# A change to a kernel

A Trainium2 kernel in Tile. Each change is traced through the code before it is run; then its result is given, and at the end why.

## The inputs

From the reference program:

~~~python
kernel_name = 'mk_xattn_ffn_d4_seqx_r8_414ad1'
~~~

The reference program's inputs, by name, type and shape:

~~~text
x: float32 [4, 256, 256]
ctx_1024: float32 [4, 512, 128]
mask_BxS2_bf1: bool [4, 512]
L0_xattn_Wq: float32 [256, 256]
L0_xattn_bq: float32 [256]
L0_xattn_Wk: float32 [128, 256]
L0_xattn_bk: float32 [256]
L0_xattn_Wv: float32 [128, 256]
L0_xattn_bv: float32 [256]
L0_xattn_Wkv_dca: float32 [128, 512]
L0_xattn_bkv_dca: float32 [512]
L0_xattn_qn_w: float32 [16]
L0_xattn_qn_b: float32 [16]
L0_xattn_kn_w: float32 [16]
L0_xattn_kn_b: float32 [16]
L0_xattn_kn_dca_w: float32 [16]
L0_xattn_kn_dca_b: float32 [16]
L0_xattn_Wo: float32 [256, 256]
L0_xattn_bo: float32 [256]
L0_ffn_A: float32 [64, 16, 256]
L0_ffn_B: float32 [64, 256, 16]
L0_ffn_W: float32 [256, 256]
L0_ffn_bias: float32 [256]
L1_xattn_Wq: float32 [256, 2048]
L1_xattn_Wk: float32 [128, 1024]
L1_xattn_Wv: float32 [128, 1024]
L1_xattn_Wo: float32 [2048, 256]
L1_ffn_gate_weight: float32 [8, 256]
L1_ffn_w_gate: float32 [8, 176, 256]
L1_ffn_w_up: float32 [8, 176, 256]
L1_ffn_w_down: float32 [8, 256, 176]
L1_ffn_sw_gate: float32 [352, 256]
L1_ffn_sw_up: float32 [352, 256]
L1_ffn_sw_down: float32 [256, 352]
L2_xattn_Wq: float32 [256, 2048]
L2_xattn_Wk: float32 [128, 1024]
L2_xattn_Wv: float32 [128, 1024]
L2_xattn_Wo: float32 [2048, 256]
L2_ffn_Wg: float32 [2, 256]
L2_ffn_W0a: float32 [512, 256]
L2_ffn_b0a: float32 [512]
L2_ffn_W0b: float32 [256, 512]
L2_ffn_b0b: float32 [256]
L2_ffn_W1a: float32 [512, 256]
L2_ffn_b1a: float32 [512]
L2_ffn_W1b: float32 [256, 512]
L2_ffn_b1b: float32 [256]
L3_xattn_Wq: float32 [256, 2048]
L3_xattn_Wk: float32 [128, 1024]
L3_xattn_Wv: float32 [128, 1024]
L3_xattn_Wo: float32 [2048, 256]
L3_ffn_W_r: float32 [256, 1]
L3_ffn_b_r: float32 [1]
L3_ffn_W1: float32 [256, 1024]
L3_ffn_b1: float32 [1024]
L3_ffn_W2: float32 [1024, 256]
L3_ffn_b2: float32 [256]
L3_ffn_position_ids: int32 [4, 512]
L3_ffn_cache_position: int32 [512]
~~~

## The kernel

This version passes the check below. Parts that the changes do not touch are left out, as marked.

~~~python
import math
from contextlib import ExitStack
import concourse.bass as bass
import concourse.tile as tile
from concourse import mybir
from concourse.masks import make_identity
from concourse._compat import with_exitstack
F32 = mybir.dt.float32
U8 = mybir.dt.uint8
I32 = mybir.dt.int32
AF = mybir.ActivationFunctionType
ALU = mybir.AluOpType
AX = mybir.AxisListType
PSUM = bass.MemoryType.PSUM
P = 128
B, S, D = 4, 256, 256
NC = S // P
# ... lines 18 to 27 left out
MOST = 20
# ... lines 29 to 37 left out
def general_path(ctx: ExitStack, tc: tile.TileContext, t, out: bass.AP):
    nc = tc.nc
    const = ctx.enter_context(tc.tile_pool(name="g_const", bufs=1))
# ... lines 41 to 43 left out
    psum = ctx.enter_context(tc.tile_pool(name="g_psum", bufs=2, space=PSUM))
    def bank(tag, shape, name):
        return psum.tile(shape, F32, tag=tag, name=name, bufs={"s": 3, "o": 1}.get(tag, 2))
    x_sb = []
# ... lines 48 to 99 left out
        after = layernorm(0, f"{name}_0")
# ... lines 101 to 138 left out
    with ExitStack() as c0:
        l0 = c0.enter_context(tc.tile_pool(name="g_l0", bufs=1))
# ... lines 141 to 324 left out
    with tc.tile_pool(name="g_maskp", bufs=1) as mp:
# ... lines 326 to 330 left out
    def attention(L, m_sb, n_sb):
        with tc.tile_pool(name=f"g_att{L}", bufs=2) as ap:
            for b, xnT in normalised(f"a{L}"):
                outs = []
# ... lines 335 to 398 left out
    with tc.tile_pool(name="g_f0", bufs=2) as fp:
# ... lines 400 to 469 left out
    with tc.tile_pool(name="g_f1", bufs=2) as fp:
# ... lines 471 to 562 left out
    with tc.tile_pool(name="g_f2", bufs=2) as fp:
# ... lines 564 to 629 left out
    slots = late.tile([P, KSEL], F32, tag="slots", name="slots")
    nc.gpsimd.iota(
        slots, pattern=[[1, KSEL]], base=1, channel_multiplier=0, allow_small_or_imprecise_dtypes=True
    )
    attention(3, *mn)
    with tc.tile_pool(name="g_f3", bufs=1) as fp:
        xns = []
        pw = bank("mm", [P, S], "pw")
        for b in range(B):
            keep = fp.tile([P, NC, D], F32, tag=f"xn{b}", name=f"xn3_{b}")
            xn, xnT = layernorm(b, f"f3_{b}", keep=keep)
            xns.append(xn)
# ... lines 642 to 733 left out
        for b in range(B):
            i, r0 = b // 2, KSEL * (b % 2)
            res = fp.tile([P, NC, D], F32, tag="res", name=f"res{b}", bufs=2)
            for c in range(NC):
# ... lines 738 to 745 left out
                nc.vector.scalar_tensor_tensor(
                    res[:, c, :], xns[b][:, c, :], left_out[:, c, b : b + 1], x_sb[b][:, c, :],
# ... lines 748 to 754 left out
def bounded_path(ctx: ExitStack, tc: tile.TileContext, t, out: bass.AP, over):
    nc = tc.nc
    const = ctx.enter_context(tc.tile_pool(name="const", bufs=1))
    small = ctx.enter_context(tc.tile_pool(name="small", bufs=4))
    lnp = ctx.enter_context(tc.tile_pool(name="lnp", bufs=2))
# ... lines 760 to 766 stand in the diff
            return banks["ring"].tile(shape, F32, tag=tag, name=name, bufs={"o": 2, "ring": 6}[tag])
        return banks["psum"].tile(shape, F32, tag=tag, name=name, bufs={"s": 4, "mm": 2}.get(tag, 1))
    x_sb = [const.tile([P, NC, D], F32, tag=f"x{b}", name=f"x_sb{b}") for b in range(B)]
    c_sb = const.tile([P, B, NK, DC], F32, tag="c_sb", name="c_sb")
    def load_x(b):
        nc.sync.dma_start(x_sb[b], t["x"][b].rearrange("(p c) d -> p c d", c=NC))
    def load_c(b):
        (nc.sync if b else nc.scalar).dma_start(c_sb[:, b], t["ctx"][b].rearrange("(k p) c -> p k c", p=P))
    def load_fw(tag, shape, parts, name, pool=None, wait=False):
        w = (pool or fwp).tile(shape, F32, tag=tag, name=name)
        for dst, src in parts(w):
            if wait:
                waiting.append((dst, src))
# ... lines 780 to 782 left out
    waiting = []
# ... lines 784 to 788 left out
    def load_waiting(n=1):
        for dst, src in waiting[:n]:
            behind(nc.sync.dma_start(dst, src), done["head"])
        del waiting[:n]
# ... lines 793 to 804 left out
    class Norm:
        def __init__(self, b, name):
# ... lines 807 to 811 left out
            for c in range(NC):
                nc.vector.bn_stats(st[:, c, :], x_sb[b][:, c, :])
# ... lines 814 to 816 left out
        def tokens(self, keep=None):
            xn = keep if keep is not None else lnp.tile([P, NC, D], F32, tag="xn", name=f"xn_{self.name}")
            for c in range(NC):
                nc.vector.tensor_scalar(
                    xn[:, c, :], x_sb[self.b][:, c, :], self.mv[:, c, 0:1], self.rstd[:, c : c + 1],
                    ALU.subtract, ALU.mult,
                )
            return xn
# ... lines 825 to 834 left out
    def layernorm(b, name, keep=None):
        xn = Norm(b, name).tokens(keep)
        return xn, layernorm_T(xn, name)
    def normalised(name):
        after = layernorm(0, f"{name}_0")
# ... lines 840 to 845 left out
    def load_raw(L, i, after=None, tiles=None):
        wq, wk, wv, wo = (t[f"L{L}_{n}"] for n in ("wqT", "wkT", "wvT", "wo"))
        h0, g0 = 4 * i, 2 * i
        if tiles is None:
            tiles = [
                rawp.tile(shape, F32, tag=f"{n}_t", name=f"{n}_{L}_{i}")
                for n, shape in (("wq", [P, 4, D]), ("wk", [P, 2, DC]), ("wv", [P, 2, DC]), ("wo", [P, 4, D]))
            ]
        wq_t, wk_t, wv_t, wo_t = tiles
        for dst, src, a, z in ((wq_t, wq, h0, 4), (wk_t, wk, g0, 2), (wv_t, wv, g0, 2), (wo_t, wo, h0, 4)):
            dma = nc.sync.dma_start(dst, src[a * P : (a + z) * P, :].rearrange("(h e) d -> e h d", e=P))
            if after:
                behind(dma, after)
        raws[L, i] = wq_t, wk_t, wv_t, wo_t
    def folding(L, m_sb, n_sb):
        for i in range(4):
            h0 = 4 * i
            if (L, i) not in raws:
                load_raw(L, i)
            wq_t, wk_t, wv_t, wo_t = raws.pop((L, i))
            for g in range(2):
# ... lines 867 to 884 left out
                pn = bank("mm" if "ring" in banks else "os"[g], [P, 2, D], f"pn_{L}_{i}_{g}")
# ... lines 886 to 897 left out
        for _ in folding(L, *mn):
            pass
        return mn
    done = {}
# ... lines 902 to 905 left out
    with tc.manual_schedule(engines={E.PE, E.Activation, E.DVE, E.Pool}):
        c0 = ExitStack()
        l0 = c0.enter_context(tc.tile_pool(name="l0", bufs=1, side="right"))
# ... lines 909 to 1052 left out
        def project_v(b, later=None):
            for k0 in range(0, NK + 1, 2):
# ... lines 1055 to 1058 left out
                def kept(k0=k0, pv=pv):
# ... lines 1060 to 1106 left out
        cols = l0.tile([P, 4, 2], F32, tag="cols", name="cols")
        def columns_of_norms():
            wide = [P, 3, 2, HD0]
# ... lines 1110 to 1151 left out
        def transposed(b, c0, wait=False):
# ... lines 1153 to 1172 left out
            else:
                k0 = (c0 - NC) * P
                dst, src = kT[:, :, k0 : k0 + 2 * P], pt.rearrange("p c q t -> p q c t")
                wide = dst.rearrange("p q (c t) -> p q c t", c=2)
# ... lines 1177 to 1213 left out
        def quotient(b, hg, po, oT):
# ... lines 1215 to 1222 left out
            nc.vector.transpose(
                z.rearrange("p f (i x) -> p f i x", i=2), rz[:, :, :, None].to_broadcast([P, NB0, 2, HD0])
# ... lines 1225 to 1231 left out
        def output0(b, chunks=range(NC)):
            for c in chunks:
# ... lines 1234 to 1244 left out
                nc.gpsimd.tensor_tensor(x_sb[b][:, c, :], x_sb[b][:, c, :], y_sb, ALU.add)
# ... lines 1246 to 1249 left out
        class Arrows:
# ... lines 1251 to 1272 left out
            def routes(self):
# ... lines 1274 to 1285 left out
                route_b = route[:, :, None].to_broadcast([P, NA, RA])
# ... lines 1287 to 1289 left out
                nc.gpsimd.tensor_tensor(sq, route_b, v[:, None, :].to_broadcast([P, NA, RA]), ALU.mult)
            def turned(self):
# ... lines 1292 to 1300 left out
            def output(self):
# ... lines 1302 to 1311 left out
                nc.gpsimd.tensor_tensor(x_sb[b][:, c, :], x_sb[b][:, c, :], ys, ALU.add)
        warm(9)
        context_T(0)
        norm = Norm(0, "a0_0")
        last_context(0)
        mq = head_sums(by_head(wq0))
        xn = norm.tokens()
# ... lines 1319 to 1343 left out
        sc0.sum(NC, NC + 2)
        ones_of_values()
        sc0.root_aside(0, NC)
        last_context(1)
        sc0.sum(NC + 2, NQK)
# ... lines 1349 to 1355 stand in the diff
        sc0.scaled(NC, NC + 2)
        transposed(0, 2)
# ... lines 1358 to 1365 stand in the diff
        def ahead(b, i):
            n = b + 1
            if n < B:
                if i == (3 if n == 1 else 5):
                    scale[n].root()
                    scale[n].scaled()
                elif i == 7 and n > 1:
                    transposed(n, 4)
        def between(b, i):
            n = b + 1
            if n == 1:
# ... lines 1377 to 1382 left out
                elif i == 1:
# ... lines 1384 to 1386 left out
                elif i == 2:
                    scale[n].sum()
                    scale[n].power()
                elif i == 5:
                    transposed(n, 0)
                    transposed(n, 2)
                elif i == 6:
                    transposed(n, 4)
            elif n < B:
# ... lines 1396 to 1399 left out
                elif i == 1:
                    project_q(n)()
                elif i == 2:
# ... lines 1403 to 1406 left out
                elif i == 3:
                    project_v(n)
                    scale[n].sum()
                elif i == 4:
                    scale[n].power()
                elif i == 6:
# ... lines 1413 to 1421 stand in the diff
                output0(b - 1, (i - i0,))
            if b == 1:
                if i == 0:
                    bias_rows()
                elif i == 1:
                    bias_columns()
                elif i == 2:
                    output_bias()
            if b == B - 1:
# ... lines 1431 to 1434 left out
                elif i == 1:
# ... lines 1436 to 1440 left out
                elif i == 2:
                    score_bound()
                elif i == 3:
# ... lines 1444 to 1448 left out
            if b == B - 1:
                if i in (0, 2, 6):
                    norms["f", i // 2] = Norm(min(i // 2, 2), f"f0_{min(i // 2, 2)}")
                if i in (1, 3, 7):
                    xns["f", i // 2] = norms["f", i // 2].tokens()
# ... lines 1454 to 1461 left out
        before = None
# ... lines 1463 to 1486 left out
        arrows[0].turned()
        arrows[0].output()
        output0(B - 1)
        c0.close()
        late = ctx.enter_context(tc.tile_pool(name="late", bufs=1))
        mnp = ctx.enter_context(tc.tile_pool(name="mnp", bufs=1))
        raw1 = first.enter_context(ExitStack())
        rawp = raw1.enter_context(tc.tile_pool(name="raw1", bufs=2))
# ... lines 1495 to 1500 left out
        for n in range(B * NC):
            if n + 2 < B * NC:
                arrows[n + 2].routes()
            if n:
                arrows[n].turned()
            if n % NC == 0:
                if n + 3 < B * NC:
                    arrows[n + 3] = Arrows(n + 3)
# ... lines 1509 to 1514 stand in the diff
                k = n // NC + 2
                if k < B:
                    xnTs["f", k] = layernorm_T(xns["f", k + (k == 2)], f"f0_{k}")
                if n == 7:
                    first_xnT = layernorm_T(xn1, "a1_0")
                    next(fold)
                arrows[n].output()
                for _ in range((0, 0, 1, 1, 2, 2, 1, 0)[n]):
                    next(fold)
                if n + 3 < B * NC:
                    arrows[n + 3] = Arrows(n + 3)
# ... lines 1526 to 1533 stand in the diff
                xns["f", 3] = norm.tokens()
            if 2 <= n < 2 + B:
                b = n - 2
                c2 = w0.tile([P, NK, DC], F32, tag="z0", name=f"c2_{b}")
                for k in range(NK):
                    nc.scalar.activation(
                        c2[:, k], c_sb[:, b, k], AF.Square, accum_out=csq[:, b * NK + k : b * NK + k + 1]
# ... lines 1541 to 1548 stand in the diff
        bm = small.tile([P, 1], F32, tag="bm", name="bm")
        nc.vector.tensor_reduce(bm[:1], pb[:1, :], AX.X, ALU.max)
        yield
        pc = bank("mm", [P, P], "pbc")
        nc.tensor.transpose(pc[: B * NK, :], csq, ident)
# ... lines 1554 to 1564 left out
    NB = S // 32 * 2
    def attention(L, m_sb, n_sb, first_xnT=None, after=None, at_end=None, chunk=None, within=None):
        with tc.tile_pool(name=f"att{L}", bufs=2) as ap:
            xnTs, xns, xxs, norms, qTs, pqs, outs, sums = {}, {}, {}, {}, {}, {}, {}, {}
# ... lines 1569 to 1572 left out
            def s_sums(eng, a11, a12, a21, a22, s1, s2, s4):
                eng.tensor_tensor(s1, a21, a22, ALU.add)
                eng.tensor_tensor(s2, s1, a11, ALU.subtract)
                eng.tensor_tensor(s4, a12, s2, ALU.subtract)
                eng.tensor_tensor(a21, a11, a21, ALU.subtract)
            def t_sums(eng, b11, b12, b21, b22, t1, t2, t4, t3=None):
                eng.tensor_tensor(t1, b12, b11, ALU.subtract)
                eng.tensor_tensor(t2, b22, t1, ALU.subtract)
                eng.tensor_tensor(t4, b21, t2, ALU.subtract)
                eng.tensor_tensor(b12 if t3 is None else t3, b22, b12, ALU.subtract)
# ... lines 1583 to 1619 left out
            def seven(of, u, tag="mm", between=None):
                ps = []
                for n, which in (("a", (1, 6, 7, 5)), ("b", (2, 3, 4))):
# ... lines 1623 to 1625 left out
                    for k, pair in enumerate(of):
                        for at, i in enumerate(which):
                            lhsT, rhs = pair[i]
# ... lines 1629 to 1632 left out
                    ps.append(p)
                return ps
            def four(w, pa, pb):
# ... lines 1636 to 1638 left out
                nc.vector.tensor_tensor(w[:, 1::2, :], w[:, 1:3, :], pa[:, 3:4, :].to_broadcast([P, 2, P]), ALU.add)
# ... lines 1640 to 1647 left out
            def heads(b, hp):
                u = f"{L}_{b}_{hp}"
                pT = ap.tile([P, NK, 2 * S], F32, tag="pT", name=f"pT{u}")
                qT = qTs.pop((b, hp)).rearrange("p i s -> p (i s)")
# ... lines 1652 to 1665 left out
                done["head"] = nc.scalar.copy(raw, po).ins
                outs[b, hp] = raw
                half = ap.tile([P, 2, 2 * S], F32, tag="half", name=f"half{u}", bufs=1 if L == 1 else 2)
                if (b, hp) == units[-1]:
                    nc.gpsimd.tensor_tensor(half[:, 0], pT[:, 0], pT[:, 1], ALU.add)
                    return half, pT
                nc.gpsimd.tensor_tensor(half, pT[:, 0:2], pT[:, 2:4], ALU.add)
                return half, None
            def summed(b, hp, half, pT):
                u = f"{L}_{b}_{hp}"
                if pT is not None:
                    nc.vector.tensor_tensor(half[:, 1], pT[:, 2], pT[:, 3], ALU.add)
                part = half[:, 0]
                nc.vector.tensor_tensor(part, half[:, 0], half[:, 1], ALU.add)
                turned = ap.tile([P, NB, 32], F32, tag="turned", name=f"turned{u}")
                nc.vector.transpose(turned.rearrange("p f i -> p (f i)"), part)
                if hp % 4 == 0:
                    sums[b, hp // 4] = ap.tile([P, 4, NB], F32, tag="sums", name=f"sums{u}")
                nc.vector.tensor_reduce(sums[b, hp // 4][:, hp % 4, :], turned, AX.X, ALU.add)
            oxs, rzs = {}, {}
            def quotients(b, quarter):
                u = f"{L}_{b}_{quarter}"
                pz = bank("t", [P, 4, NB], f"pz{u}")
                nc.tensor.matmul(
                    pz.rearrange("p i f -> p (i f)"),
                    lhsT=quad,
                    rhs=sums.pop((b, quarter)).rearrange("p i f -> p (i f)"),
                    start=True,
                    stop=True,
                )
                rz = rzs[b, quarter] = ap.tile([P, 4, NB], F32, tag="rz", name=f"rz{u}")
                nc.vector.tensor_scalar(rz, pz, 1.0e-37, None, ALU.max)
                nc.vector.reciprocal(rz, rz)
            def divided(b, hp, eng):
# ... lines 1700 to 1705 stand in the diff
            class Output:
                def __init__(self, b, quarter):
                    self.b, self.u = b, f"{L}_{b}_{quarter}"
                    self.of = [
                        products(
                            o_blocks(outs.pop((b, hp))), [oxs[b, hp][:, i, :] for i in range(3)],
# ... lines 1712 to 1717 left out
                def add(self):
                    w = ap.tile([P, 4, P], F32, tag="qT", name=f"w{self.u}", bufs=3)
                    four(w, *self.ps)
                    x = x_sb[self.b].rearrange("p c (e d) -> p (c e) d", d=P)
                    nc.vector.tensor_tensor(x, x, w, ALU.add)
            def last_output(b, chunk=None):
                for c in range(NC):
                    py = bank("s", [P, D], f"py{L}_{c}")
                    for hp in range(H // 4, H // 2):
                        for j in range(2):
                            nc.tensor.matmul(
                                py,
                                lhsT=outs[b, hp][:, j * S + c * P : j * S + (c + 1) * P],
                                rhs=n_sb[:, 2 * hp + j, :],
                                start=(hp == H // 4 and j == 0),
                                stop=(hp == H // 2 - 1 and j == 1),
                            )
                    nc.vector.tensor_tensor(x_sb[b][:, c, :], x_sb[b][:, c, :], py, ALU.add)
                    if chunk:
# ... lines 1737 to 1742 stand in the diff
                        norms[b + 1] = Norm(b + 1, f"a{L}_{b + 1}")
                    elif hp == 3:
                        xns[b + 1] = norms[b + 1].tokens()
                if n == 0:
                    first_queries(1)
                    x_sums(0)
                elif n + 1 < len(units):
# ... lines 1750 to 1756 left out
                if n:
                    summed(*units[n - 1], *half)
# ... lines 1759 to 1764 left out
                half = heads(b, hp)
                if prev and i == 0:
                    quotients(*last)
                if prev and i in (1, 2):
                    for k in (2 * i - 2, 2 * i - 1):
                        divided(last[0], h0 + k, nc.gpsimd)
# ... lines 1771 to 1777 left out
                    if last != (B - 1, 0):
                        out.products()
                        out.add()
                if after:
# ... lines 1782 to 1789 stand in the diff
            last_output(B - 1, chunk)
    NMOST = (B * S * 2 + NE * (P - 1)) // P
    NBLK = MOST
    N8 = B * NC
    FR = NE * FE
    FL = FE - P
    f1s = ExitStack()
    fx = f1s.enter_context(tc.tile_pool(name="f1x", bufs=1))
# ... lines 1798 to 1800 left out
    waiting.append((gw, t["F1_gwT"].rearrange("(d p) e -> p d e", p=P)))
# ... lines 1802 to 1845 left out
    dram = f1s.enter_context(tc.tile_pool(name="f1d", bufs=1, space=bass.MemoryType.DRAM))
    xd = dram.tile([B * S, D], F32, tag="xd", name="xd")
    yd = dram.tile([NBLK * P, D], F32, tag="yd", name="yd")
# ... lines 1849 to 1853 left out
    begins = counted("begins", [P, NBLK + 1], [[P, NBLK + 1]])
# ... lines 1855 to 1875 left out
    def chosen(b):
# ... lines 1877 to 1888 left out
        def wide(a):
            return a[:, :, None].to_broadcast([P, NC, NE])
# ... lines 1891 to 1894 left out
        nc.vector.tensor_tensor(lg, pl, wide(mx), ALU.subtract)
# ... lines 1896 to 1901 left out
        nc.vector.tensor_tensor(sc[:, :, :NE], sc[:, :, :NE], wide(sm), ALU.mult)
# ... lines 1903 to 1916 left out
        nc.vector.tensor_tensor(cw[:, cs, :], cw[:, cs, :], wide(den), ALU.mult)
    ahead1 = {}
    def beside1(b, hp):
        if b == 0:
            load_waiting(2)
        if b > 0:
            if hp == 3:
                ahead1[b] = Norm(b - 1, f"f1_{b - 1}")
            elif hp == 4:
                ahead1[b] = ahead1[b].tokens()
            elif hp == 5:
                turned1(b - 1, ahead1[b])
            elif hp == 6:
# ... lines 1930 to 1932 left out
    with tc.manual_schedule(engines={E.PE, E.Activation, E.DVE, E.Pool}):
        back = ExitStack()
        backp = back.enter_context(tc.tile_pool(name="back", bufs=4, side="right"))
        with tc.tile_pool(name="f1", bufs=2) as fp:
# ... lines 1937 to 1943 left out
            class Shared:
# ... lines 1945 to 1965 left out
                def down(self, c):
                    py = self.py[c] = bank("mm", [P, D], f"pysh{self.b}_{c}")
                    for k in range(NS + 1):
                        m = min(P, FS - k * P)
                        nc.tensor.matmul(
                            py, lhsT=self.gT[:m, k, c * P : (c + 1) * P], rhs=wds[:m, k, :],
                            start=(k == 0), stop=(k == NS),
                        )
# ... lines 1974 to 1995 left out
                slot = tile8("slot", [P, N8, NE])
# ... lines 1997 to 2018 left out
            def lists():
                sl, ws = state["sl"], state["ws"]
                wide = [P, 2, N8, NBLK + 1]
# ... lines 2022 to 2041 left out
            def listed(units, beside):
# ... lines 2043 to 2045 left out
                for n in units:
                    if n in beside:
                        shared[beside[n][0]].gate([beside[n][1]])
                    i, c = divmod(n, N8)
                    at = lp.tile([P, P], F32, tag="at", name=f"at{n}", bufs=6)
# ... lines 2051 to 2054 left out
            def indices():
                who = tile8("who", [P, NBLK], I32, fp)
                nc.vector.tensor_copy(who, state["plist"][:, 0, :])
                wslot = tile8("wslot", [P, NBLK], F32, fp)
                nc.vector.tensor_copy(wslot, state["plist"][:, 1, :])
                where = backp.tile([P, 2, N8], I32, tag="where", name="where", bufs=1)
                nc.vector.tensor_scalar(where, state["sl"], float(NBLK * P - 1), None, ALU.min)
                ge = tile8("eb", [1, NBLK, NE - 1])
                nc.vector.scalar_tensor_tensor(
                    ge, state["bb"][:1, None, 1:].to_broadcast([1, NBLK, NE - 1]), float(P),
                    begins[:1, :NBLK, None].to_broadcast([1, NBLK, NE - 1]), ALU.mult, ALU.is_le,
                )
                ebf = tile8("ebf", [1, NBLK])
                nc.vector.tensor_reduce(ebf, ge, AX.X, ALU.add)
                ebi = tile8("ebi", [1, NBLK], I32, fp)
# ... lines 2070 to 2072 left out
                nc.vector.scalar_tensor_tensor(within, used, float(NBLK), within, ALU.is_le, ALU.mult)
                state.update(who=who, wslot=wslot, where=where, ebi=ebi)
            class Block:
# ... lines 2076 to 2083 left out
                def turn_in(self):
                    pt = bank("to"[self.j % 2], [P, ND, P], f"pxg{self.j}")
                    for d in range(ND):
                        nc.tensor.transpose(pt[:, d, :], self.xg[:, d * P : (d + 1) * P], ident)
                    self.xgT = fp.tile([P, ND, P], F32, tag="xgT", name=f"xgT{self.j}", bufs=3)
                    nc.scalar.copy(self.xgT, pt)
                def weights(self):
                    j = self.j
                    self.e = nc.values_load(
                        state["ebi"][0:1, j : j + 1], engines=[E.PE, E.DVE], min_val=0, max_val=NE - 1,
                        skip_runtime_bounds_check_because="a sum of NE - 1 comparisons",
                    )
                    self.w = fp.tile([P, ND, FQ], F32, tag="we", name=f"we{j}")
                    nc.vector.tensor_copy(self.w[:, :, None, :], wr1[:, :, bass.ds(self.e, 1), :])
                    self.rows = slice(64 * (j % 2), 64 * (j % 2) + FL)
# ... lines 2099 to 2129 left out
                def store(self):
                    j = self.j
                    yr = fp.tile([P, D], F32, tag="yr", name=f"yr{j}", bufs=3)
                    done["slots"] = nc.scalar.activation(
# ... lines 2134 to 2136 left out
            class Back:
# ... lines 2138 to 2145 left out
                def add(self):
                    xc = x_sb[self.b][:, self.c, :]
                    for i in range(2):
                        nc.vector.tensor_tensor(xc, xc, self.y[:, i, :], ALU.add)
            shared = [Shared(b) for b in range(2)]
            norm = Norm(B - 1, f"f1_{B - 1}")
            shared[0].up([0, 1])
            xn = norm.tokens()
            shared[0].gate([0, 1])
            shared[0].up([2])
            turned1(B - 1, xn)
            shared[0].gate([2])
            shared[1].up([0])
            chosen(B - 1)
            shared[0].down(0)
            shared[0].down(1)
            shared[1].up([1])
            shared[1].gate([0])
            shared[0].add(0)
            shared[0].add(1)
            ranks()
            shared[1].up([2])
            shared.append(Shared(2))
            shared[2].up([0, 1])
            lists()
            listed(range(2 * N8), {4: (1, 1), 8: (1, 2), 12: (2, 0)})
            shared[1].down(0)
            indices()
            shared[1].add(0)
            listing.close()
            rawp = later.enter_context(tc.tile_pool(name="raw2", bufs=3))
            blocks = [Block(j) for j in range(NBLK)]
            for j in range(4):
                blocks[j].gather()
            shared[1].down(1)
            shared[2].gate([1])
            shared[2].up([2])
            shared[1].add(1)
            blocks[0].weights()
            shared.append(Shared(3))
            shared[3].up([0])
            shared[2].gate([2])
            shared[2].down(0)
# ... lines 2189 to 2197 stand in the diff
                    if j >= 0:
                        blocks[j + 2].weights()
                    blocks[j + 2].turn_in()
                if 0 <= j + 1 < NBLK:
                    blocks[j + 1].rise()
                if j == NBLK - 1:
                    shared[3].up([1, 2])
                if 0 <= j < NBLK:
                    blocks[j].fall()
                    if j % 2 == 0 and j + 1 < NBLK:
                        blocks[j + 1].other_rows()
                    if j % 2 or j == NBLK - 1:
                        pair = blocks[j - j % 2 : j + 1]
                        for one in pair:
                            one.last_rows()
                        for one in pair:
                            one.store()
                if j == 1:
                    mn = folded(2)
                    load_raw(
                        2, 0, done["slots"],
                        (mn[1][:, 8:12, :], mn[0][:, 1, 12:14, :], mn[0][:, 1, 14:16, :], mn[1][:, 12:16, :]),
                    )
                if j in (5, 9, 13):
                    load_raw(2, j // 4, done["slots"])
            fold = folding(2, *mn)
            backs = {}
            shared[3].gate([1, 2])
# ... lines 2226 to 2235 stand in the diff
                if n == 3:
                    norm = Norm(0, "a2_0")
                if n == 4:
                    xn = norm.tokens()
                if n in (4, 6):
# ... lines 2241 to 2244 left out
            later.close()
    f1s.close()
# ... lines 2247 to 2251 left out
    FK = F2 // P
    FA = ND * F2 + FK
    fwp = ctx.enter_context(tc.tile_pool(name="fwp", bufs=1))
# ... lines 2255 to 2279 left out
    for e in range(2):
        waiting.append((b2b[:, e, :], t[f"F2_b{e}b"].partition_broadcast(P)))
    f2s, f2r = ExitStack(), ExitStack()
    f2x = f2s.enter_context(tc.tile_pool(name="f2x", bufs=1))
    wg2 = f2x.tile([P, D, 2], F32, tag="wg2", name="wg2")
    waiting.append((wg2.rearrange("p d e -> p (d e)"), t["F2_wgT"].rearrange("d e -> (d e)").partition_broadcast(P)))
    dram2 = ctx.enter_context(tc.tile_pool(name="f2d", bufs=1, space=bass.MemoryType.DRAM))
# ... lines 2287 to 2330 left out
        slot, d = make("slot", [P, n]), make("d", [P, n])
# ... lines 2332 to 2344 left out
        at, to = tile2("at", [P, NBLK2]), tile2("to", [P, NBLK2])
# ... lines 2346 to 2349 left out
        state2.update(at=at, to=to, few=few)
# ... lines 2351 to 2362 left out
        nc.vector.tensor_scalar(sel, state2["at"][:, 3 : 3 + n], state2["rank"][1], None, ALU.is_ge)
# ... lines 2364 to 2368 left out
    def lanes2(c0, c1, make):
        n = c1 - c0
        slot = state2["rank"][0]
        wide = [P, n, NBLK2]
        ge, lt = make("ge", wide), make("lt", wide)
        nblk, ln = make("nblk", [P, n]), make("ln", [P, n])
        for w, at in ((ge, state2["at"]), (lt, state2["to"])):
# ... lines 2376 to 2380 left out
        state2.update(one=ge, end=lt, lane=ln)
    def places2(c0, c1, make, place):
        n = c1 - c0
        ge, lt, ln = state2["one"], state2["end"], state2["lane"]
        wide = [P, n, NBLK2]
# ... lines 2386 to 2389 left out
        for i, at in enumerate(ats):
# ... lines 2391 to 2395 left out
    def rows2(c0, c1, make):
        one, n = state2["one"], c1 - c0
# ... lines 2398 to 2411 left out
        some, who = tile2("some", [P, NBLK2]), tile2("who", [P, NBLK2], I32)
        nc.vector.tensor_copy(who, pl)
        nc.vector.tensor_copy(some, pl)
        state2.update(some=some, who=who)
# ... lines 2416 to 2418 left out
        nc.vector.tensor_tensor(every, pl, state2["some"], ALU.add)
        nc.vector.tensor_copy(who, every)
        state2.update(who=who)
    class Block2:
# ... lines 2423 to 2430 left out
        def turn_in(self):
            pt = bank("to"[(self.i + self.i // 5) % 2], [P, ND, P], f"pxg2_{self.i}")
            for d in range(ND):
                nc.tensor.transpose(pt[:, d, :], self.xg[:, d * P : (d + 1) * P], ident)
            self.xgT = state2["pool"].tile([P, ND, P], F32, tag="xgT", name=f"xgT2_{self.i}", bufs=3)
            nc.scalar.copy(self.xgT, pt)
        def weights(self, fp):
            if self.i < len(known2):
                e = known2[self.i]
                self.wa, self.wb, self.bb = w2a[:, e], w2b[:, e], b2b[:, e : e + 1, :]
                return
            self.none, self.some, ebi = state2["expert"][self.i]
            self.e = nc.values_load(
                ebi, engines=[E.DVE, E.Activation], min_val=0, max_val=1,
                skip_runtime_bounds_check_because="the outcome of a comparison",
            )
            self.wa = fp.tile([P, FA], F32, tag="wa", name=f"wa2_{self.i}", bufs=2)
            nc.vector.tensor_copy(self.wa[:, None, :], w2a[:, bass.ds(self.e, 1), :])
            self.bb = b2b[:, bass.ds(self.e, 1), :]
# ... lines 2450 to 2453 left out
        def rise(self):
# ... lines 2455 to 2462 left out
            nc.vector.tensor_tensor(
                self.z, ph, self.wa[:, ND * F2 :, None].to_broadcast([P, FK, P]), ALU.add
# ... lines 2465 to 2476 left out
        def fall(self, fp):
# ... lines 2478 to 2483 left out
            done["slots2"] = nc.vector.tensor_tensor(y[:, None, :], py[:, None, :], self.bb, ALU.add).ins
            nc.sync.dma_start(yd2[self.i * P : (self.i + 1) * P, :], y)
    class Back2:
# ... lines 2487 to 2493 left out
        def add(self):
            xc = x_sb[self.b][:, self.c, :]
            nc.vector.tensor_tensor(xc, xc, self.y, ALU.add)
    blocks2 = [Block2(i) for i in range(NBLK2)]
# ... lines 2498 to 2500 left out
    def beside2(b, hp):
        at = 8 * b + hp
# ... lines 2503 to 2505 left out
        if at in rows_from:
# ... lines 2507 to 2509 left out
        if at == 16:
            back.close()
            state2["pool"] = f2r.enter_context(tc.tile_pool(name="f2r", bufs=1, side="right"))
        if b == 0:
            load_waiting(1 if hp < 4 else 5)
        if b > 0:
            if hp == 3:
                ahead2[b] = Norm(b - 1, f"f2_{b - 1}")
            elif hp == 4:
                routed2(b - 1, ahead2[b].tokens())
        if b == B - 1:
# ... lines 2521 to 2524 left out
            elif hp == 6:
# ... lines 2526 to 2529 left out
            elif hp == 7:
                for i in range(2):
                    blocks2[i].gather()
# ... lines 2533 to 2539 left out
    def end2():
        blocks2[2].gather()
        nc.scalar.preload_act_table_set("gelu_and_others")
        for i in range(2):
            blocks2[i].turn_in()
            blocks2[3 + i].gather()
        blocks2[0].weights(None)
    def chunk2(c):
        if c == 0:
            blocks2[0].rise()
            blocks2[0].active(lambda n: token_tile("xn", "hb2_0"))
    with tc.manual_schedule(engines={E.PE, E.Activation, E.DVE, E.Pool}):
        attention(2, *mn, first_xnT=first_xnT, after=beside2, at_end=end2, chunk=chunk2, within=within2)
        with tc.tile_pool(name="f2", bufs=2) as fp, tc.tile_pool(name="raw3", bufs=4) as rawp:
# ... lines 2554 to 2556 left out
            def rise2(i):
                blocks2[i].rise()
                blocks2[i].active(lambda n: fp.tile([P, FK, P], F32, tag=n, name=f"{n}_{i}"))
                blocks2[i].others(fp)
# ... lines 2561 to 2563 left out
            norm = Norm(lastb, f"f2_{lastb}")
            for i in range(1, 4):
                blocks2[i].weights(fp)
            blocks2[2].turn_in()
            rise2(1)
            routed2(lastb, norm.tokens())
            blocks2[0].fall(fp)
            load_raw(3, 0, done["slots2"])
            blocks2[3].turn_in()
# ... lines 2573 to 2579 stand in the diff
            blocks2[4].turn_in()
            rise2(3)
            blocks2[2].fall(fp)
            last_lists2(tile2l)
            for i in range(5, 8):
                blocks2[i].gather()
            experts2(tile2l)
            rows2(N6, N8, tile2l)
            rise2(4)
            blocks2[4].either()
            blocks2[3].fall(fp)
            blocks2[5].weights(fp)
            next(fold)
# ... lines 2593 to 2606 stand in the diff
                if i + 1 < NBLK2:
                    rise2(i + 1)
                    if i + 2 < NBLK2:
                        blocks2[i + 2].weights(fp)
                    blocks2[i + 1].either()
                if i == 5 or i + 1 == NBLK2:
                    if i + 1 == NBLK2:
# ... lines 2614 to 2621 stand in the diff
                if i == 6:
                    xn = norm.tokens()
            f2r.close()
            back3 = f2r.enter_context(tc.tile_pool(name="back3", bufs=2, side="right"))
            for n in range(3, 8):
# ... lines 2627 to 2633 left out
    f2s.close()
# ... lines 2635 to 2655 left out
    slots = late.tile([P, KSEL], F32, tag="slots", name="slots")
    nc.gpsimd.iota(
        slots, pattern=[[1, KSEL]], base=1, channel_multiplier=0, allow_small_or_imprecise_dtypes=True
    )
    fp = ctx.enter_context(tc.tile_pool(name="f3", bufs=1))
    def tile3(n, shape):
        return fp.tile(shape, F32, tag=n, name=n)
# ... lines 2663 to 2669 left out
        return fp.tile(shape, F32, tag=n, name=f"{n}_{b}", bufs=2)
    class Router:
        def __init__(self, b, norm=True):
            self.b = b
            if norm:
                self.norm = Norm(b, f"f3_{b}")
        def tokens(self):
            self.norm.tokens(xn3[self.b])
            for c in range(NC):
                self.weight(c)
# ... lines 2680 to 2685 left out
        def weights(self):
            b = self.b
            nc.vector.tensor_scalar(wts[:, b, :], wts[:, b, :], br, None, ALU.add)
            self.diag = tile3b("diag", [P, NC, P], b)
            for c in range(NC):
                nc.vector.tensor_scalar(self.diag[:, c, :], ident, wts[:, b, c : c + 1], None, ALU.mult)
# ... lines 2692 to 2728 left out
        def rest(self):
            b = self.b
            nc.vector.tensor_scalar(left_out[:, b, :], taken3[:, b, :], -1.0, 1.0, ALU.mult, ALU.add)
            for c in range(NC):
                nc.vector.scalar_tensor_tensor(
                    x_sb[b][:, c, :], xn3[b][:, c, :], left_out[:, b, c : c + 1], x_sb[b][:, c, :],
# ... lines 2735 to 2749 left out
    class LastRouter(Router):
        def chunk(self, c):
            x = x_sb[self.b][:, c, :]
# ... lines 2753 to 2765 left out
        def tokens_of(self, c):
            mv, rstd = self.stats
            nc.vector.tensor_scalar(
                xn3[self.b][:, c, :], x_sb[self.b][:, c, :], mv[:, 0:1], rstd, ALU.subtract, ALU.mult
# ... lines 2770 to 2791 left out
    def fall3(i, k0, k1, cols=slice(0, D)):
        if k0 == 0:
            po3[i] = bank("mm", [P, D], f"po3_{i}_{cols.start}")
        for k in range(k0, k1):
            nc.tensor.matmul(
                po3[i][:, cols], lhsT=hT[:, k, i * P : (i + 1) * P], rhs=w32[:, k, cols],
                start=(k == 0), stop=(k == F3 // P - 1),
            )
    def block(i, cols=slice(0, D)):
        nc.vector.tensor_tensor(blk[:, i, cols], po3[i][:, cols], b32[:, cols], ALU.add)
    def put(i, chunks=range(NC), cols=slice(0, D), store=True):
        ps = {}
        for c in chunks:
            for b in (2 * i + 1, 2 * i):
                r = slice(KSEL * (b % 2), KSEL * (b % 2 + 1))
                py = ps[b, c] = bank("s", [P, D], f"py3_{b}_{c}_{cols.start}")
                nc.tensor.matmul(py[:, cols], lhsT=pickT[r, i, c, :], rhs=blk[r, i, cols], start=True, stop=True)
        for b in (2 * i + 1, 2 * i):
            for c in chunks:
# ... lines 2811 to 2817 stand in the diff
        at = 8 * b + hp
        if at == 0:
            backs[2].add()
            backs[3].add()
        if at in rows_from:
# ... lines 2823 to 2825 left out
        if at == 16:
            f2r.close()
# ... lines 2828 to 2831 left out
        if b > 0:
            if hp == 3:
                routers[b - 1] = Router(b - 1)
            elif hp == 4:
                routers[b - 1].tokens()
                routers[b - 1].weights()
            elif hp == 5:
                routers[b - 1].spread()
            elif hp == 6:
                routers[b - 1].places()
        if b > 1:
            if hp == 1:
                routers[b - 2].gathered()
            elif hp == 2:
# ... lines 2846 to 2848 left out
    with tc.manual_schedule(engines={E.PE, E.Activation, E.DVE, E.Pool}):
        pr = bank("t", [P, ND, P], "pwr")
        nc.vector.memset(ones_s, 1.0)
        for d in range(ND):
            wide = tile3b("diag", [P, NC, P], f"wr{d}")
            nc.vector.tensor_copy(wide[:, 0, :], wr[:, d : d + 1].to_broadcast([P, P]))
            nc.tensor.matmul(pr[:, d, :], lhsT=wide[:, 0, :], rhs=ident, start=True, stop=True)
        nc.vector.tensor_copy(wrb, pr.rearrange("p d q -> p (d q)"))
        last = LastRouter(B - 1, norm=False)
# ... lines 2858 to 2862 left out
        f3t = ctx.enter_context(tc.tile_pool(name="f3t", bufs=1))
# ... lines 2864 to 2866 left out
        last.weights()
# ... lines 2868 to 2874 left out
        put(0, [0], store=False)
        rise3(range(NK3), 2 * KSEL, 4 * KSEL)
        routers[2].rest()
        last.rest()
        put(0, [1])
        a, z = slice(0, P), slice(P, D)
# ... lines 2881 to 2887 stand in the diff
        )
        block(1, z)
        put(1, cols=z)
    return again
def tile_cross_attention_blocks(tc: tile.TileContext, t, out: bass.AP):
    nc = tc.nc
    with tc.tile_pool(name="over", bufs=1) as pool:
# ... lines 2895 to 2898 left out
def _laid_out(a, np):
    cat, T = np.concatenate, np.transpose
    d = {
        "x": a["x"],
        "ctx": a["ctx_1024"],
# ... lines 2904 to 2936 left out
    for L in (1, 2, 3):
# ... lines 2938 to 2958 left out
~~~

## The check

Each version is built for the chip and then run in the instruction-level simulator with its race detector on. The run must end, and the outputs must be finite and agree with the reference within bounds. A version can fail by a data race, a semaphore race, a deadlock, NaN or inf, wrong values, a read of memory that it has not written, or a refusal by the build. The simulator fills memory that was never written with NaN and refuses most reads of bytes that still belong to an earlier tile. Tile gives a tile its slot at its first write; tiles of one tag take their slots in the order in which the code first writes them, while other ready work may be reordered; a deadlock over slots is found when the kernel is built. The race detector takes semaphore waits and drains, with what follows from them, as order. Queue order serves between TensorE's matmuls and transposes, except in the row-tile case below; on another engine it does not order a compute instruction's write after an earlier compute instruction's read, whatever the distance. It also counts as data races, when nothing orders them, two engines on one PSUM bank and 32-partition quadrant, reads included; two matmuls from different row tiles of one tiling mode into one bank and quadrant; and two Pool instructions in which different Q7 cores both read or both write the same 16 partitions, the cores being counted from each operand's start partition. A wait on an engine's compute instruction covers its earlier compute instructions. Most reads of SBUF or PSUM bytes last written under another tensor's name are refused, padding included.

## Change 1, to the kernel above

~~~diff
--- before.py
+++ after.py
@@ -760,7 +760,8 @@
     first = ctx.enter_context(ExitStack())
     f0w = first.enter_context(tc.tile_pool(name="f0w", bufs=1, side="right"))
     w0 = first.enter_context(tc.tile_pool(name="w0", bufs=2, side="right"))
-    banks = {"ring": first.enter_context(tc.tile_pool(name="ring", bufs=6, space=PSUM))}
+    ring = ctx.enter_context(ExitStack())
+    banks = {"ring": ring.enter_context(tc.tile_pool(name="ring", bufs=6, space=PSUM))}
     def bank(tag, shape, name):
         if "ring" in banks:
             tag = tag if tag == "o" else "ring"
@@ -1349,7 +1350,8 @@
         sc0.power(NC, NQK)
         kept = []
         project_v(0, kept)
-        kept.pop(0)()
+        for one in kept[:2]:
+            one()
         sc0.scaled(0, NC)
         second = transposed(0, 0, True)
         sc0.root(NC, NQK)
@@ -1358,8 +1360,7 @@
         sc0.scaled(NC + 2, NQK)
         second()
         transposed(0, 4)
-        for one in kept:
-            one()
+        kept[2]()
         norm = Norm(1, "a0_1")
         first_xn = norm.tokens()
         scale, norms, xns, arrows, oTs = {}, {}, {1: first_xn}, {}, {}
@@ -1413,9 +1414,9 @@
                     transposed(n, 0)
                     transposed(n, 2)
             if n + 1 < B:
-                if i == 5:
+                if i == (5 if n == 1 else 6):
                     norms[n + 1] = Norm(n + 1, f"a0_{n + 1}")
-                elif i == 6:
+                elif i == (6 if n == 1 else 7):
                     xns[n + 1] = norms[n + 1].tokens()
             i0 = 4 if b == B - 1 else 6
             if b > 0 and i in (i0, i0 + 1):
@@ -1509,6 +1510,8 @@
                     arrows[n + 3].vectors()
                 for _ in range((0, 0, 1, 1, 2, 2, 1, 1)[n]):
                     next(fold)
+                if n == 6:
+                    xn1 = norm.tokens()
                 if n:
                     arrows[n].output()
             else:
@@ -1526,8 +1529,6 @@
                     arrows[n + 3].vectors()
             if n == 5:
                 norm = Norm(0, "a1_0")
-            if n == 6:
-                xn1 = norm.tokens()
             if n == 0:
                 norm = Norm(3, "f0_3")
             if n == 1:
@@ -1541,8 +1542,6 @@
                     )
         next(fold, None)
     first.close()
-    del banks["ring"]
-    banks["psum"] = ctx.enter_context(tc.tile_pool(name="psum", bufs=2, space=PSUM))
     def bound():
         pb = bank("mm", [P, 3 * H], "pbm")
         nc.tensor.matmul(pb[:1, :], lhsT=ident_sum, rhs=msq.rearrange("p l h -> p (l h)"), start=True, stop=True)
@@ -1700,6 +1699,9 @@
                 wide = ap.tile([P, NB, 32], F32, tag="turned", name=f"wide{L}_{b}_{hp}")
                 nc.vector.transpose(wide, rzs[b, hp // 4][:, hp % 4, :, None].to_broadcast([P, NB, 32]))
                 eng.tensor_tensor(outs[b, hp], outs[b, hp], wide.rearrange("p f i -> p (f i)"), ALU.mult)
+            def divided_half(k, wide, c, eng):
+                o = outs[B - 1, 4 + k].rearrange("p (h c s) -> p c h s", h=2, c=NC)
+                eng.tensor_tensor(o[:, c], o[:, c], wide[:, c], ALU.mult)
             def o_sums(b, hp, eng):
                 ox = oxs[b, hp] = ap.tile([P, 3, P], F32, tag="ox", name=f"ox{L}_{b}_{hp}", bufs=5)
                 s_sums(eng, *o_blocks(outs[b, hp]), *(ox[:, k, :] for k in range(3)))
@@ -1737,6 +1739,10 @@
                         chunk(c)
             xnTs[0] = first_xnT if first_xnT is not None else layernorm(0, f"a{L}_0")[1]
             first_queries(0)
+            if "ring" in banks:
+                del banks["ring"]
+                ring.close()
+                banks["psum"] = ctx.enter_context(tc.tile_pool(name="psum", bufs=2, space=PSUM))
             for n, (b, hp) in enumerate(units):
                 if b + 1 < B:
                     if hp == 1:
@@ -1782,8 +1788,18 @@
                     after(b, hp)
             summed(*units[-1], *half)
             out.products(lambda: quotients(B - 1, 1))
+            widths = []
+            for k in range(0, 4, 2):
+                wide = ap.tile([P, 2, NB, 32], F32, tag="half", name=f"wide{L}_{k}", bufs=1 if L == 1 else 2)
+                for j in range(2):
+                    nc.vector.transpose(
+                        wide[:, j], rzs[B - 1, 1][:, k + j, :, None].to_broadcast([P, NB, 32])
+                    )
+                    widths.append(wide[:, j].rearrange("p f i -> p (f i)").rearrange("p (h c s) -> p c h s", h=2, c=NC))
+                divided_half(k, widths[k], 0, nc.gpsimd)
+                divided_half(k + 1, widths[k + 1], 0, nc.vector)
             for k in range(4):
-                divided(B - 1, 4 + k, nc.vector if k % 2 else nc.gpsimd)
+                divided_half(k, widths[k], 1, nc.vector if k % 2 else nc.gpsimd)
             out.add()
             if at_end:
                 at_end()
@@ -2189,9 +2205,10 @@
             shared[3].gate([0])
             blocks[1].weights()
             shared[2].add(0)
+            blocks[0].turn_in()
             shared[2].down(1)
             shared[2].add(1)
-            for j in range(-2, NBLK + 1):
+            for j in range(-1, NBLK + 1):
                 if j + 2 < NBLK:
                     if j + 2 >= 4:
                         blocks[j + 2].gather()
@@ -2226,10 +2243,12 @@
             nc.scalar.preload_act_table_set("exp_and_others")
             for n in range(NC):
                 backs[n] = Back(n)
+            shared[3].down(0)
             for n in range(N8):
                 next(fold)
                 if n < NC:
-                    shared[3].down(n)
+                    if n:
+                        shared[3].down(n)
                     shared[3].add(n)
                 if 2 <= n < 2 + NC:
                     backs[n - 2].add()
@@ -2573,7 +2592,6 @@
             rise2(2)
             blocks2[4].weights(fp)
             blocks2[1].fall(fp)
-            load_raw(3, 1, done["slots2"])
             ranks2(N6, N8, tile2l)
             lanes2(N6, N8, tile2l)
             places2(N6, N8, tile2l, lambda b: fp.tile([P, NC, P], F32, tag="at", name="at2_l", bufs=1))
@@ -2593,14 +2611,14 @@
             blocks2[5].turn_in()
             blocks2[8].gather()
             blocks2[6].turn_in()
+            blocks2[6].weights(fp)
             blocks2[4].fall(fp)
-            load_raw(3, 2, done["slots2"])
+            load_raw(3, 1, done["slots2"])
             for n in range(NC):
                 backs[n] = Back2(n, fp)
             for i in range(5, NBLK2):
                 if i == 5:
                     rise2(5)
-                    blocks2[6].weights(fp)
                     blocks2[5].either()
                 if i + 2 < NBLK2:
                     blocks2[i + 2].turn_in()
@@ -2614,8 +2632,9 @@
                         nc.scalar.preload_act_table_set("exp_and_others")
                     next(fold)
                 blocks2[i].fall(fp)
+                if i in (5, 6):
+                    load_raw(3, i - 3, done["slots2"])
                 if i == 5:
-                    load_raw(3, 3, done["slots2"])
                     for n in range(NC):
                         backs[n].add()
                     norm = Norm(0, "a3_0")
@@ -2811,7 +2830,9 @@
                 xc = x_sb[b][:, c, cols]
                 nc.vector.scalar_tensor_tensor(xc, ps[b, c][:, cols], wts[:, b, c : c + 1], xc, ALU.mult, ALU.add)
             if store:
-                (nc.scalar if i else nc.sync).dma_start(out[b].rearrange("(p c) d -> p c d", c=NC), x_sb[b])
+                (nc.scalar if i and not b % 2 else nc.sync).dma_start(
+                    out[b].rearrange("(p c) d -> p c d", c=NC)[:, :, cols], x_sb[b][:, :, cols]
+                )
     routers = {}
     bounds = bound()
     def beside3(b, hp):
@@ -2881,7 +2902,7 @@
         fall3(1, 0, NK3, a)
         block(1, a)
         fall3(1, 0, 4, z)
-        put(1, cols=a, store=False)
+        put(1, cols=a)
         fall3(1, 4, NK3, z)
         again = nc.values_load(
             over[0:1, 0:1], min_val=0, max_val=1, skip_runtime_bounds_check_because="it is written as 0 or 1"
~~~

### Trace

1. Hunks in order.
- a. The PSUM pool `ring` (tags "o" 2, "ring" 6) moves from `first` to its own `ring` stack on `ctx`.
- b, c. `kept[0]` and `kept[1]` run early; `kept[2]` runs after `transposed(0, 4)`.
- d. `Norm` and `tokens` for n+1 move one step later when n != 1 (tag "xn", `lnp` bufs 2).
- e, f. `xn1 = norm.tokens()` at n == 6 moves ahead of `arrows[n].output()`.
- g, i. The switch from "ring" to "psum" moves into `attention`, after `first_queries(0)`.
- h, j. New `divided_half`; new `wide` tiles under tag "half" with `bufs=1 if L == 1 else 2`; readers on Pool and DVE; writes into `outs[3, 4..7]`.
- k. `blocks[0].turn_in()` hoisted; the loop starts at j = -1.
- l. `shared[3].down(0)` hoisted before `next(fold)` (tag "mm").
- m, n, o. `load_raw(3, 1..3)` moved later (`raw3`, bufs 4); `blocks2[6].weights` moved earlier (tag "wa", bufs 2).
- p, q. Output stores split by `cols`, with the queue choice changed.

2. Shapes in hunk j. S = 256, so NB = 256 // 32 * 2 = 16. `wide` is [P, 2, 16, 32] F32, 1024 elements or 4096 bytes per partition. `half` is [P, 2, 512], also 4096 bytes, so the tag does not grow. `wide[:, j]` flattens to 512 = h 2 × c 2 × s 128. `outs` is 2·S = 512 wide and indexed `j * S + c * P` in `last_output`, which matches "(h c s)". The views `o[:, c]` and `wide[:, c]` are both [P, 2, 128] and cover the same elements the old `divided` covered. Pool's operands: `wide` comes from `ap` (SBUF), and `outs` is `raw`, already multiplied by `nc.gpsimd` in `divided`, filled by `nc.scalar.copy(raw, po)` out of PSUM. Indices: `rzs[3, 1][:, k + j]` equals `hp % 4` for hp = 4 + k + j. The arithmetic is equal to the old form.

3. Slots of tag "half" for L = 2 and 3 (bufs 2). The last two `half` tiles are released once `summed` has read them; `summed(*units[-1], *half)` is written before the new loop. `wide_0` takes one slot and `wide_2` the other. Both stay live until the second loop reads `c = 1`. Two live tiles fit two slots.

4. Slots of tag "half" for L = 1 (bufs 1). The loop by hand:
- k = 0: `wide1_0` is first written by the transpose into `wide[:, 0]`. It needs the one slot, held by the `half` of unit (3, 7). That tile's readers are in `summed` (add, transpose of `part`), which come earlier and depend on nothing later. The slot passes. Then `divided_half(0, widths[0], 0, gpsimd)` and `divided_half(1, widths[1], 0, vector)`.
- k = 2: `wide1_2` is first written by the transpose into `wide[:, 0]` on DVE. It needs the same slot, so it waits for the release of `wide1_0`, which depends on all of its accessors.
- Second loop: k = 0 reads `widths[0]` (`wide1_0`) on Pool, k = 1 reads `widths[1]` (`wide1_0`) on DVE, k = 2 and 3 read `wide1_2`.
So `wide1_0` has two readers written after the first write of `wide1_2`, one of them on DVE.

5. Does that close into a cycle? The first write of `wide1_2` is a DVE instruction, and it waits on `divided_half(1, widths[1], 1, nc.vector)`, a DVE instruction written after it. The Trainium skill, PSUM — Partial Sum Buffer, states that the VectorE queue is strict FIFO. If DVE keeps the written order, the transpose blocks the queue and the reader behind it never issues. If the scheduler may reorder, the late readers need only `wide1_0` and `outs[3, 4]`, `outs[3, 5]`, all ready, and could be hoisted ahead; there is no data cycle.

6. Which case holds for layer 1? `attention(2, ...)` is printed inside `tc.manual_schedule(engines={E.PE, E.Activation, E.DVE, E.Pool})`, and every other hand-interleaved phase of `bounded_path` opens with the same line. The call for L = 1 stands in left-out lines; lines 1930 to 1932 directly after `beside1` are where it fits, and the next printed line opens a fresh `manual_schedule` block. The wrapper of that call is not printed. The printed body (`after`, `between`, engine-by-engine placement) is one function for all three layers, and `first_xnT`, `beside1` and `bufs=1 if L == 1` show that layer 1 runs through it. Under written order on DVE the cycle of step 5 is certain and is found at build.

7. Hunks a, g, i: PSUM space. `ring` holds 2 + 6 = 8 banks; `psum` holds s 4 + mm 2 + t 1 + o 1 = 8 banks. `ring.close()` precedes the opening of `psum`, so they never coexist. `first_queries(0)` for L = 1 now takes ring tiles. If it leaves a PSUM tile in `pqs` for a later reader, that read would follow the pool's close; the body of `first_queries` is left out. The pool `psum` opens on `ctx` while `att1` is open; they are in different memories. `bank` looks at `banks` on each call, so `bound()` later gets "mm" in `psum`.

8. Hunks b, c. `range(0, NK + 1, 2)`: layer 0 transposes chunks 0, 2, 4 with two query chunks, so NK = 4 and k0 = 0, 2, 4, three closures. Indices 0 to 2 all run once. Ring tiles are evacuated earlier, which only eases the six slots.

9. Hunks d to f. For n = 2, `norms[3]` is made at i = 6 and `xns[3]` at i = 7; `ahead` tests `i == 7`, so that step exists. A later first write under "xn" cannot jump ahead of the readers of the tile whose slot it takes. At n == 6, `norm` is `Norm(0, "a1_0")` from the end of n = 5, and `x_sb[0]` was finished by `arrows[0]` and `arrows[1]`. Whether both earlier "xn" tiles are consumed rests on n = 1 and 3, where `layernorm_T(xns["f", ...])` runs; both precede n = 6.

10. Hunk k. Old j = -2 did only `blocks[0].turn_in()`: gather needs j + 2 ≥ 4, weights need j ≥ 0. The hoist keeps it once, after `blocks[0].gather()`. Hunk l: `py` holds one "mm" slot across `next(fold)`, whose body is partly left out; `add(0)` follows at n = 0.

11. Hunks m to o. `folding` loads a missing raw itself (`if (L, i) not in raws`); its yield points are left out, so a double load cannot be settled. Tag "wa": weights(5), then weights(6) make two live if `wa` of block 4 is finished by `rise2(4)`; `known2` and `others` are not printed.

12. Hunks p, q. `put(0, [1])` stores b = 1, 0 at full width. `put(1, cols=a)` stores columns 0:128 of b = 3, 2, and `put(1, cols=z)` columns 128:256. Disjoint DRAM ranges, every column once, 512-byte runs, each after its `scalar_tensor_tensor` on the same tile.

13. Weighing. The one fault visible in printed lines is two simultaneously live `wide` tiles under a one-slot tag at L = 1, with a DVE reader of the first written behind the DVE writer of the second. It would show at build, ahead of any run-time fault from steps 7 or 11, which rest on unprinted code. It would vanish only if layer 1 were freely scheduled. The forecast is a slot deadlock found at build.

Verdict before the run: it deadlocks (chance of passing: 17 in 100).

### Result

The version deadlocked.

~~~text
DeadlockException: Deadlock detected!
Tile wide1_2_4569 (needed by I-4570, InstStreamTranspose from kernel.py::1795) is waiting for a slot of tag 'half' of pool 'att1' (bufs=1); all of that tag's slots are held by wide1_0_4564.
If the tiles on a line above must be live at the same time, raise bufs= for their tag or give some of them another tag.
  line 2976, in kernel: with _tile.TileContext(nc) as tc:
~~~

## Trying a fix

Steps 4 to 6 found this fault: wide1_2_4569, first written by I-4570, waits for the one slot of tag 'half' in pool 'att1', held by wide1_0_4564. The repair must keep all four widths live; one tile in the two-slot tag "pT" does.

~~~diff
--- before.py
+++ after.py
@@ -1790,11 +1790,11 @@
             out.products(lambda: quotients(B - 1, 1))
             widths = []
+            wide = ap.tile([P, 4, NB, 32], F32, tag="pT", name=f"wide{L}")
             for k in range(0, 4, 2):
-                wide = ap.tile([P, 2, NB, 32], F32, tag="half", name=f"wide{L}_{k}", bufs=1 if L == 1 else 2)
                 for j in range(2):
                     nc.vector.transpose(
-                        wide[:, j], rzs[B - 1, 1][:, k + j, :, None].to_broadcast([P, NB, 32])
-                    )
-                    widths.append(wide[:, j].rearrange("p f i -> p (f i)").rearrange("p (h c s) -> p c h s", h=2, c=NC))
+                        wide[:, k + j], rzs[B - 1, 1][:, k + j, :, None].to_broadcast([P, NB, 32])
+                    )
+                    widths.append(wide[:, k + j].rearrange("p f i -> p (f i)").rearrange("p (h c s) -> p c h s", h=2, c=NC))
                 divided_half(k, widths[k], 0, nc.gpsimd)
                 divided_half(k + 1, widths[k + 1], 0, nc.vector)
~~~

The four widths fill 4 x 16 x 32 = 2048 elements, exactly one "pT" slot, so no tag grows. That slot belonged to an earlier unit whose readers are all written before the loop, so no wait points forward. Left-out users of "pT" are the new risk. Faults hidden so far may show in the moved PSUM pool, the raw loads or the expert weights of later phases. Chance of passing: 77 in 100.

The patched version passed the check.

The run confirms that the build no longer deadlocks and the check passes; the patched version was not run on a chip. The patch cures the fault and keeps every first half ahead of the second halves. "must keep all four widths live" holds only for that order: at L = 1 each pair's second halves could instead run inside the loop. NK = 4 and the remaining readers of "pT" rest on left-out lines. No hunk was tested alone.

## Why change 1 failed

By Tile's slot rule a tile takes its slot at its first write, so tiles that are live together need as many slots. Before the change, `bufs=1` sufficed for tag "half" at L = 1 because `summed`, which reads each `half`, is written before the next `heads`. The old `divided` took its widths under "turned", each read directly after its transpose.

On a chip. The build stops while the instructions are being ordered, so no program exists and nothing reaches a chip.

The trace in hindsight. The forecast was right. Step 4 decided it, and step 5 closed the cycle under written order. Step 6 rested on left-out lines for the wrapper of the L = 1 call; the result settles that the late readers were not hoisted. Steps 7, 10 and 11 rested in part on unprinted bodies, and step 8 inferred NK = 4 without seeing it. The patched version differs from the failing one only in the `wide` tiles, so the pool switch, the hoisted `down(0)` and the moved `load_raw` and `weights` calls pass the check together in it. No second fault showed.

To carry over. When a change gives new tiles an existing tag, count how many are live at once against that tag's `bufs` for every value of its condition, here `1 if L == 1 else 2`. Look for readers of an earlier tile that are written after the first write of the next one on the same engine, or that stand on another engine behind an instruction which needs the next tile, as the Pool reader of `widths[0]` does here.
